# A change to a kernel

A Trainium2 kernel in raw Bass. Each change is traced through the code before it is run; then its result is given, and at the end why.

## The inputs

From the reference program:

~~~python
kernel_name = 'mk_gnn_resnorm_d2_gnn_r8_558a12'
~~~

The reference program's inputs, by name, type and shape:

~~~text
x: float32 [6250, 64]
src: int32 [200000]
dst: int32 [200000]
edge_type_50: int32 [200000]
L0_gnn_relation_emb: float32 [50, 64]
L0_gnn_fc_w: float32 [64, 128]
L0_gnn_fc_b: float32 [64]
L1_gnn_initial_weight: float32 [64, 64]
L1_gnn_w_ih: float32 [12288, 4096]
L1_gnn_w_hh: float32 [12288, 4096]
L1_gnn_b_ih: float32 [12288]
L1_gnn_b_hh: float32 [12288]
~~~

## The kernel

This version passes the check below. Parts that the changes do not touch are left out, as marked.

~~~python
from contextlib import ExitStack
import concourse.bass as bass
from concourse import mybir
ALU = mybir.AluOpType
ACT = mybir.ActivationFunctionType
AX = mybir.AxisListType.X
F32 = mybir.dt.float32
BF16 = mybir.dt.bfloat16
I32 = mybir.dt.int32
P = 128
NODES = 125
BIG = float(2.0 ** 100)
# ... lines 13 to 15 left out
KT = 4
GE = KT * P
def ds(start, n):
    return bass.ds(start, n)
def loop(eng, lo, hi, step=1):
    return eng.bass.Fori(lo, hi, step, engines=(eng.engine,), hint_back_edge=True)
def wait(eng, sem, value):
    if isinstance(value, int) and value <= 0:
        return
    eng.wait_ge(sem, value)
def wait_pool(pool, tick, sem, value):
    if isinstance(value, int) and value <= 0:
        return
    pool.wait_ge(sem, value)
    pool.sem_inc(tick, 1)
class Chain:
    def __init__(self, eng, sem, tick=None):
        self.eng, self.sem, self.tick, self.base, self.n = eng, sem, tick, 0, 0
# ... lines 34 to 37 left out
    def mark(self, ins):
        self.n += 1
        ins.then_inc(self.sem, 1)
    def sync(self):
        self.eng.wait_ge(self.sem, self.base + self.n)
    def loop(self, hi, step, per, body):
        assert hi % step == 0
        before = self.base + self.n
# ... lines 46 to 50 left out
        self.base, self.n = before + hi * per, 0
BLOCK_BACK = 4
def blocks_from(eng, table, i0, n, top):
    _, v = eng.bass.values_load_multi_w_load_instructions(
        table[0:1, ds(i0 + BLOCK_LEAD - BLOCK_BACK, n + BLOCK_BACK)], engines=(eng.engine,), min_val=0, max_val=top,
        skip_runtime_bounds_check_because="the table is held below the number of blocks")
# ... lines 57 to 60 left out
def pipelined(eng, n, body, table=None, top=0, link=None):
# ... lines 62 to 66 left out
    before = link.base + link.n if link else 0
# ... lines 68 to 73 left out
        link.base, link.n = (n - UNROLL) * PER_GROUP + before, 0
    steps(n, LAG, lambda u: (False, u < 1, u < 2, True))
PER_GROUP = 8
def gnn_kernel(nc, x, src, dst, typ, relT, fc_w, fc_b, w_ih, w_hh, h_col, h_mat, b_ih, b_hh, out):
    N, C = x.shape
    E = src.shape[0]
    R = relT.shape[1]
    NB = N // NODES
    assert NB * NODES == N and NODES <= P and NB % 10 == 0 and NB <= 64
    PS = 125
    ES = E // PS
# ... lines 85 to 88 left out
    NG = -(-NG0 // 8) * 8
    T1 = NG * KT
    MIN_ROUNDS = -(-(-(-E // GE)) // UNROLL)
    NGD = -(-(-(-E // GE)) // 8) * 8
# ... lines 93 to 95 left out
    W = 128
    ONE, SC = C, C + 1
    FLAT = C * C
    KC = FLAT // P
    RC = 3 * FLAT // 512
    PC = KC // 4
# ... lines 102 to 108 stand in the diff
        def sem(name):
# ... lines 110 to 116 stand in the diff
        ident_f = sb("ident_f", [P, P])
        ident_b = sb("ident_b", [P, P], BF16)
        x0 = sb("x0", [P, NB, C])
        p12 = sb("p12", [P, 2 * R])
        group_block = sb("group_block", [P, BLOCK_LEAD + NG], I32)
# ... lines 122 to 132 stand in the diff
        stage_row = sb("stage_row", [PS, 2, 16], I32)
        stage_rec = sb("stage_rec", [PS, 2, 16, 4], I32)
        tick = sem("tick")
        staged = [sem(f"staged{h}") for h in range(2)]
        scattered = [sem(f"scattered{h}") for h in range(2)]
        def stage_scatter(sp, b, h):
            wait(sp, scattered[h], b * 256)
            t0 = b * 32 + h * 16
            sp.dma_start(stage_row[:, h, :], row[:, ds(t0, 16)]).then_inc(staged[h], 16)
            sp.dma_start(stage_rec[:, h].rearrange("p t f -> p (t f)"),
                         rec[:, ds(t0, 16), :].rearrange("p t f -> p (t f)")).then_inc(staged[h], 16)
# ... lines 144 to 149 left out
        with ExitStack() as ph:
            def sb1(name, shape, dt=F32):
                return ph.enter_context(nc.sbuf_tensor(name, shape, dt))
# ... lines 153 to 158 left out
            part_f = sb1("part_f", [P, 1])
            tri = sb1("tri", [P, P])
            ones = sb1("ones", [P, P])
# ... lines 162 to 169 left out
            counts = sb1("counts", [PS, NB])
# ... lines 171 to 173 left out
            base = sb1("base", [PS, NB])
            tot = sb1("tot", [P, NB])
            n_groups_i = sb1("n_groups_i", [P, NB], I32)
# ... lines 177 to 182 stand in the diff
            grp_f = sb1("grp_f", [GP, 4, GE])
            grp_hi = sb1("grp_hi", [GP, 4, GE])
# ... lines 185 to 190 left out
            win_f = sb1("win_f", [P, NGD])
# ... lines 192 to 198 left out
            ps_small = ps1("ps_small", [P, 2, 256])
# ... lines 200 to 212 left out
            hot_rdy, hot_used = sem1("hot_rdy"), sem1("hot_used")
# ... lines 214 to 300 left out
            @block.tensor
            def _(pe):
# ... lines 303 to 309 stand in the diff
                    pe.wait_ge(grp_rdy, v + 1)
                    wait(pe, tp_used, i - 1)
                    pe.transpose(ps_t[:, i % 2, 0:GP], grp_f[:, c, k * P:(k + 1) * P] if v == 0 else
                                 grp_hi[:, c, k * P:(k + 1) * P], ident_f[0:GP, 0:GP]).then_inc(tp_rdy, 1)
                pe.wait_ge(h_ld, 16)
                def chunk(k, s, tile=None):
                    for pc in range(PC):
                        pe.wait_ge(piece_ld[pc % RING], k * (PC // RING * 16) + (pc // RING + 1) * 16)
                        if pc == 0:
                            wait(pe, gate_cp, k - 1)
                        for q in range(4):
                            kc = pc * 4 + q
                            mm = pe.matmul(ps_gate[:, s, :], lhsT=h_sb[:, kc:kc + 1], rhs=ring[:, pc % RING, q, :],
# ... lines 323 to 354 left out
            def _(dve):
                link = Chain(dve, dv, dtick1)
                def block_of(to, nodes):
# ... lines 358 to 362 left out
                dve.memset(gb[:], 0.0)
                link.mark(dve.memset(blank[:], 0))
# ... lines 365 to 371 stand in the diff
                link(dve.tensor_copy(part_f[:], part_i[:]))
                link.mark(dve.tensor_scalar(ident_f[:], iota_f[:, 0:P], part_f[:], None, ALU.is_equal))
# ... lines 374 to 377 left out
                dve.sem_inc(const_rdy, 1)
# ... lines 379 to 407 left out
                    def add():
                        link.mark(dve.tensor_tensor(pos[:, t], pos[:, t], cum[:, (b - 1) % 2, 0:w], ALU.add))
# ... lines 410 to 454 left out
                link(dve.tensor_scalar(sw_f[:], end_group[:, NB - 1:NB], float(UNROLL - 1), None, ALU.add))
                link(dve.tensor_copy(n_extra[:], sw_f[:]))
# ... lines 457 to 462 stand in the diff
                link(dve.scalar_tensor_tensor(out=grp_f[:], in0=grp_hi[:], scalar=float(NB), in1=grp_hi[:],
# ... lines 464 to 468 left out
                dve.sem_inc(lim_rdy, 1)
# ... lines 470 to 500 left out
        acc = sb("acc", [P, NB, C + 1])
# ... lines 502 to 507 stand in the diff
            def __init__(self, ph, tag, src, rhs, k, cols, ready):
                self.src, self.rhs, self.k, self.cols, self.ready = src, rhs, k, cols, ready
                self.turned = ph.enter_context(nc.sbuf_tensor(f"turned_{tag}", [P, 2, 4, P], F32))
                self.ps_e = ph.enter_context(nc.psum_tensor(f"ps_e_{tag}", [P, 2, 4, P], F32))
                self.ps_a = ph.enter_context(nc.psum_tensor(f"ps_a_{tag}", [P, 2, 4, P], F32))
                self.turned_rdy, self.copied, self.made, self.taken = (
                    ph.enter_context(nc.semaphore(f"{n}_{tag}")) for n in ("turned_rdy", "copied", "made", "taken"))
            def tensor(self, pe):
                def product(i, lo, hi):
                    pe.wait_ge(self.copied, i + 1)
                    wait(pe, self.taken, i - 1)
                    for b in range(lo, hi):
                        mm = pe.matmul(self.ps_a[:, i % 2, b - lo, 0:self.cols], lhsT=self.turned[0:self.k, i % 2, b - lo, :],
# ... lines 521 to 566 left out
            def sync(self, sp):
                for half, (lo, hi) in enumerate(((0, half_cut), (half_cut, NB))):
                    sp.wait_ge(self.tab_rdy, half + 1)
                    sp.dma_start(tab_d[self.hop][lo * NODES:hi * NODES].rearrange("(b p) w -> p b w", p=NODES),
                                 tab[0:NODES, lo:hi, :]
                                 ).then_inc(self.tab_st, 16)
                sp.wait_ge(self.tab_st, 32)
        with ExitStack() as ph:
# ... lines 575 to 587 left out
            ps_p = ph.enter_context(nc.psum_tensor("ps_p", [P, 3, 128], F32))
# ... lines 589 to 594 left out
            def _(sp):
                with loop(sp, HIDDEN // 32, ES // 32) as b:
                    for h in range(2):
                        stage_scatter(sp, b, h)
            @block.gpsimd
            def _(pool):
                with loop(pool, HIDDEN // 32, ES // 32) as b:
                    for h in range(2):
                        scatter(pool, b, h)
                for h in range(2):
                    pool.wait_ge(scattered[h], ES // 32 * 256)
            @block.tensor
            def _(pe):
                pe.wait_ge(fc_ld, 48)
                pe.matmul(ps_p[0:C, 0, 0:R], lhsT=fcw[:, 0:C], rhs=rel[:], start=True, stop=True)
                pe.matmul(ps_p[0:C, 1, 0:R], lhsT=fcw[:, C:2 * C], rhs=rel[:], start=True, stop=True)
                pe.matmul(ps_p[C:C + 1, 2, 0:R], lhsT=fcb[:], rhs=rel[:], start=True, stop=True).then_inc(p_rdy, 1)
                tables.tensor(pe)
# ... lines 613 to 642 left out
            def _(act):
# ... lines 644 to 655 left out
                act.wait_ge(n_rdy, 1)
                act.activation(nn[:], nn[:], ACT.Tanh).then_inc(t_rdy, 1)
# ... lines 658 to 678 stand in the diff
            def wide(v):
                return v[:, lo:hi].unsqueeze(2).broadcast_to([P, hi - lo, C])
# ... lines 681 to 694 left out
        for hop in range(2):
            with ExitStack() as ph:
# ... lines 697 to 708 left out
                            def _(pe):
                                tables.tensor(pe)
                            @block.scalar
                            def _(act):
                                norm_root(act, 1, *halves[0])
                                tables.scalar(act, {3: lambda: norm_root(act, 2, *halves[1])})
# ... lines 715 to 724 left out
                            def _(sp):
                                tables.sync(sp)
# ... lines 727 to 757 left out
                with nc.Block() as block:
# ... lines 759 to 793 left out
                        def spread(g, p):
                            wait(pe, score_rdy, g + 1)
                            wait(pe, masked_rdy, g - 1)
                            for k in range(KT):
                                mm = pe.transpose(ps_s[:, p, k * P:(k + 1) * P],
                                                  score[:, p, k:k + 1].broadcast_to([P, P]), ident_f[:])
                            mm.then_inc(s_spread, 1)
# ... lines 801 to 872 left out
                    def _(dve):
                        link = Chain(dve, dvh)
                        def body(i, u, stages, block_of):
# ... lines 876 to 924 left out
                            if c:
# ... lines 926 to 930 left out
                                dve.scalar_tensor_tensor(out=sums_of, in0=ps_g[:, q, 0:C + 1], scalar=alpha[:, q, 1:2],
                                                         in1=kept[:, q, :], op0=ALU.mult, op1=ALU.add
                                                         ).then_inc(added, 1)
                        n = live(dve) * UNROLL
                        pipelined(dve, n, body, group_block, NB - 1, link)
                        dve.wait_ge(added, n)
                        dve.sem_inc(dtick, 1)
        with ExitStack() as ph:
            def sbl(name, shape, dt=F32):
                return ph.enter_context(nc.sbuf_tensor(name, shape, dt))
            def psl(name, shape, dt=F32):
                return ph.enter_context(nc.psum_tensor(name, shape, dt))
# ... lines 943 to 956 stand in the diff
                    return v[:, lo:hi].unsqueeze(2).broadcast_to([P, hi - lo, C])
                link(dve.tensor_reduce(mean[:, lo:hi], x0[:, lo:hi], AX, ALU.add))
# ... lines 959 to 962 left out
                dve.tensor_scalar(var[:, lo:hi], var[:, lo:hi], 1.0 / C, 1e-5, ALU.mult, ALU.add).then_inc(var_rdy, 1)
# ... lines 964 to 966 left out
            def root(act, n, lo=0, hi=NB):
# ... lines 968 to 974 stand in the diff
                    def _(dve):
                        link = Chain(dve, dvy)
                        left = iter(range(len(cuts4)))
                        def take_next():
                            i = next(left, None)
                            if i is not None:
                                times_w.take(dve, lambda lo, hi, ps: dve.tensor_tensor(
                                    y[:, lo:hi, :], ps, dis[:, lo:hi].unsqueeze(2).broadcast_to([P, hi - lo, C]), ALU.mult), i)
                        def weave(takes):
                            spare = iter(range(takes))
# ... lines 985 to 989 left out
                        for n, (lo, hi) in enumerate(halves):
                            finish(dve, weave(2) if n else link, 3 + n, lo, hi)
                            step = weave(len(cuts4) // 2 - 3) if n else link
# ... lines 993 to 1001 stand in the diff
                        root(act, 1, *halves[0])
                        times_w.scalar(act, then={2: lambda: norm_root(act, 4, *halves[1]),
                                                  len(cuts4) // 2: lambda: root(act, 2, *halves[1])})
                    @block.tensor
                    def _(pe):
# ... lines 1007 to 1034 stand in the diff
                                     x0[0:NODES, lo:hi, :]).then_inc(out_st, 16)
                    sp.wait_ge(out_st, 32)
                @block.gpsimd
# ... lines 1038 to 1109 stand in the diff
                        layernorm(dve, link, 3 + n, lo, hi)
# ... lines 1111 to 1116 stand in the diff
    import numpy as np
    import concourse.bacc as bacc
# ... lines 1119 to 1138 left out
~~~

## The check

Each version is built for the chip and then run in the instruction-level simulator with its race detector on. The run must end, and the outputs must be finite and agree with the reference within bounds. A version can fail by a data race, a semaphore race, a deadlock, NaN or inf, wrong values, a read of memory that it has not written, or a refusal by the build. The simulator fills memory that was never written with NaN and refuses most reads of bytes that still belong to an earlier tile.

## Change 1, to the kernel above

~~~diff
--- before.py
+++ after.py
@@ -102,7 +102,18 @@
     RING = 4
     K_HIST = 2 * (RC // 3)
     HISTS = (TD - 8) // (2 * RC - K_HIST) // 8 * 8
-    AB = 2 * NB + 2
+    PA = 64
+    JG = PA * ES // GE
+    assert JG * GE == PA * ES and JG % 8 == 0
+    ITS = (NGD - JG) // 8
+    LC = -(-(PA * ES // P + NB) // P)
+    LG_IT = -(-(PA * ES // P + NB) // (KT * ITS))
+    LT_IT = LG_IT * KT
+    LT = LT_IT * ITS
+    assert LT <= LC * P and LG_IT % 3 == 0 and LT_IT % 12 == 0
+    WIN = 4
+    SLOTS = NB + WIN - 1
+    B_LO, B_DST = 200, 30000
     with ExitStack() as ctx:
         def sb(name, shape, dt=F32):
             return ctx.enter_context(nc.sbuf_tensor(name, shape, dt))
@@ -110,7 +121,10 @@
             return ctx.enter_context(nc.semaphore(name))
         rec_d = nc.dram_tensor("rec_d", (P * T1, 4), I32).ap()
         tab_d = [nc.dram_tensor(f"tab{h}_d", (N, W), F32).ap() for h in range(2)]
-        y_d = nc.dram_tensor("y_d", (N, C), F32).ap()
+        y_d = nc.dram_tensor("y_d", (N, 3 * C), BF16).ap()
+        tile_d = nc.dram_tensor("tile_d", (T1 + 1, 2 * P), F32).ap()
+        list_lo_d = nc.dram_tensor("list_lo_d", (LC * P, P), BF16).ap()
+        list_tab_d = nc.dram_tensor("list_tab_d", (2, LC * P), I32).ap()
         gate_d = nc.dram_tensor("gate_d", (2 * RC, 512), F32).ap()
         iota_f = sb("iota_f", [P, 512])
         iota_b = sb("iota_b", [P, 256], BF16)
@@ -122,11 +136,14 @@
         n_extra = sb("n_extra", [P, 1], I32)
         window0 = sb("window0", [P, NGD], I32)
         n_sweeps = sb("n_sweeps", [P, 1], I32)
+        list_tile = sb("list_tile", [P, LC], I32)
+        list_blk = sb("list_blk", [P, LC], I32)
         rel_dst = sb("rel_dst", [P, NGD, KT])
         src_cols = sb("src_cols", [P, NGD, KT], I32)
         dis = sb("dis", [P, NB])
         weight = sb("weight", [P, C])
         const_rdy = sem("const_rdy")
+        landed_y = [sem(f"landed_y{i}") for i in range(4)]
         rec_e = sb("rec_e", [P, T1, 4], I32)
         rec = rec_e[0:PS, 0:ES, :]
         row = sb("row", [PS, ES], I32)
@@ -177,6 +194,13 @@
             n_groups = sb1("n_groups", [P, NB])
             end_group = sb1("end_group", [P, NB])
             gb = sb1("gb", [P, NG])
+            n_tiles = sb1("n_tiles", [P, NB])
+            end_tile = sb1("end_tile", [P, NB])
+            tile_off = sb1("tile_off", [P, NB])
+            list_no = sb1("list_no", [P, LC])
+            list_t = sb1("list_t", [P, LC])
+            list_b = sb1("list_b", [P, LC])
+            list_add = sb1("list_add", [P, LC])
             blank = sb1("blank", [P, 32, 4], I32)
             grp_dst = sb1("grp_dst", [GP, 4, GE], I32)
             grp_src = sb1("grp_src", [GP, 4, GE], I32)
@@ -303,7 +327,8 @@
                 pe.wait_ge(const_rdy, 1)
                 pe.wait_ge(cnt_rdy, 1)
                 pe.matmul(ps_small[0:PS, 0, 0:NB], lhsT=tri[0:PS, 0:PS], rhs=counts[:], start=True, stop=True)
-                pe.matmul(ps_small[:, 1, 0:NB], lhsT=ones[0:PS, :], rhs=counts[:], start=True, stop=True
+                pe.matmul(ps_small[:, 1, 0:NB], lhsT=ones[0:PS, :], rhs=counts[:], start=True, stop=True)
+                pe.matmul(ps_small[:, 1, 64:64 + NB], lhsT=ones[0:PA, :], rhs=counts[0:PA, :], start=True, stop=True
                           ).then_inc(pre_rdy, 1)
                 for i in range(2 * 4 * KT):
                     v, c, k = i // (4 * KT), i // KT % 4, i % KT
@@ -365,7 +390,8 @@
                 link.sync()
                 dve.memset(blank[:, :, 0], PAD_LO).then_inc(blank_rdy, 2)
                 dve.memset(x0[:], 0.0).then_inc(x_ld, 1)
-                link(dve.memset(rec[:, :, 3], 0))
+                link.mark(dve.memset(rec_e[0:PA, 0:ES, 3], 1))
+                link(dve.memset(rec_e[PA:PS, 0:ES, 3], 0))
                 dve.wait_ge(iota_rdy, 2)
                 dve.tensor_copy(iota_b[:], iota_i[:, 0:256])
                 dve.tensor_copy(iota_f[:], iota_i[:])
@@ -457,6 +483,31 @@
                 link(dve.tensor_scalar(n_extra[:], n_extra[:], 3, None, ALU.logical_shift_right))
                 link(dve.tensor_copy(sw_f[:], n_extra[:]))
                 link(dve.tensor_scalar(n_extra[:], sw_f[:], -float(MIN_ROUNDS), None, ALU.add))
+                link(dve.tensor_scalar(n_tiles[:], ps_small[:, 1, 64:64 + NB], float(P - 1), None, ALU.add))
+                link(dve.tensor_copy(n_groups_i[:], n_tiles[:]))
+                link(dve.tensor_scalar(n_groups_i[:], n_groups_i[:], 7, None, ALU.logical_shift_right))
+                link(dve.tensor_copy(n_tiles[:], n_groups_i[:]))
+                link(dve.tensor_tensor_scan(end_tile[:], ones[:, 0:NB], n_tiles[:], 0.0, ALU.mult, ALU.add))
+                link(dve.tensor_tensor(tile_off[:], end_group[:], n_groups[:], ALU.subtract))
+                link(dve.scalar_tensor_tensor(out=tile_off[:], in0=tile_off[:], scalar=float(KT), in1=n_tiles[:],
+                                              op0=ALU.mult, op1=ALU.add))
+                link(dve.tensor_tensor(tile_off[:], tile_off[:], end_tile[:], ALU.subtract))
+                link(dve.tensor_scalar(list_no[:], iota_f[:, 0:LC], float(P), part_f[:], ALU.mult, ALU.add))
+                link(dve.tensor_scalar(list_t[:], list_no[:], tile_off[:, 0:1], None, ALU.add))
+                link(dve.memset(list_b[:], 0.0))
+                link(dve.tensor_tensor(n_tiles[:, 0:NB - 1], tile_off[:, 1:NB], tile_off[:, 0:NB - 1], ALU.subtract))
+                link(dve.memset(n_tiles[:, NB - 1:NB], 2.0 ** 17))
+                def listed(b0, n):
+                    for b in range(n):
+                        end = end_tile[:, ds(b0 + b, 1)]
+                        link.mark(dve.tensor_scalar(list_add[:], list_no[:], end, n_tiles[:, ds(b0 + b, 1)],
+                                                    ALU.is_ge, ALU.mult))
+                        link(dve.scalar_tensor_tensor(out=list_b[:], in0=list_no[:], scalar=end, in1=list_b[:],
+                                                      op0=ALU.is_ge, op1=ALU.add))
+                        link(dve.tensor_tensor(list_t[:], list_t[:], list_add[:], ALU.add))
+                link.loop(NB, 10, 3, listed)
+                link.mark(dve.tensor_scalar(list_tile[:], list_t[:], float(T1), None, ALU.min))
+                link(dve.tensor_scalar(list_blk[:], list_b[:], float(NB - 1), None, ALU.min))
                 block_of(grp_dst[:], grp_dst[:])
                 link(dve.tensor_copy(grp_hi[:], grp_dst[:]))
                 link(dve.tensor_reduce(lowest[:], grp_hi[:], AX, ALU.min))
@@ -502,6 +553,10 @@
         m_run = sb("m_run", [P, NB])
         inv = sb("inv", [P, NB])
         a_split = sb("a_split", [P, NB, 3, R], BF16)
+        list_rel = sb("list_rel", [P, LC, P])
+        wins = sb("wins", [P, 2, P], BF16)
+        wins_list = sb("wins_list", [P, WIN * P], BF16)
+        node_a = sb("node_a", [P, 1])
         cuts4 = [(b, min(b + 4, NB)) for b in range(0, NB, 4)]
         half_cut = cuts4[len(cuts4) // 2][0]
         class Project:
@@ -658,21 +713,136 @@
                 tables.scalar(act)
                 tables.sync(act)
         with ExitStack() as ph:
-            rec_ld = ph.enter_context(nc.semaphore("rec_ld"))
+            def sbr(name, shape, dt=F32):
+                return ph.enter_context(nc.sbuf_tensor(name, shape, dt))
+            def semr(name):
+                return ph.enter_context(nc.semaphore(name))
+            CHUNKS = T1 // P
+            assert CHUNKS * P == T1 and CHUNKS % 2 == 0
+            only_lo = sbr("only_lo", [P, T1])
+            only_dst = sbr("only_dst", [P, T1])
+            by_tile = sbr("by_tile", [P, CHUNKS, 2, P])
+            no_tile = sbr("no_tile", [1, 2 * P])
+            listed = sbr("listed", [P, LC, 2, P])
+            blk_i = sbr("blk_i", [P, LC, P], I32)
+            blk_f = sbr("blk_f", [P, LC, P])
+            blk_in = sbr("blk_in", [P, LC, P])
+            rel_t = sbr("rel_t", [P, LC, P])
+            lo_b = sbr("lo_b", [P, LC, P], BF16)
+            first = sbr("first", [P, LC])
+            last = sbr("last", [P, LC])
+            shift = sbr("shift", [P, LC])
+            reach = sbr("reach", [P, 1])
+            sweeps_f = sbr("sweeps_f", [P, 2])
+            sweeps_i = sbr("sweeps_i", [P, 1], I32)
+            first_i = sbr("first_i", [P, LC], I32)
+            ps_tile = ph.enter_context(nc.psum_tensor("ps_tile", [P, 2, 4, P], F32))
+            ps_rel = ph.enter_context(nc.psum_tensor("ps_rel", [P, 2, 4, P], F32))
+            ps_reach = ph.enter_context(nc.psum_tensor("ps_reach", [P, 512], F32))
+            rec_ld, to_turn, turned_rdy, kept_rdy, to_store, tile_st, list_ld, list_st, dvr = map(semr, (
+                "rec_ld", "to_turn", "turned_rdy", "kept_rdy", "to_store", "tile_st", "list_ld", "list_st", "dvr"))
             block = ph.enter_context(nc.Block())
             @block.sync
             def _(sp):
                 sp.dma_start(rec_e[:].rearrange("p t f -> p (t f)"), rec_d.rearrange("(p t) f -> p (t f)", p=P)
                              ).then_inc(rec_ld, 16)
+                sp.wait_ge(to_store, 1)
+                sp.dma_start(tile_d[T1:T1 + 1], no_tile[:]).then_inc(tile_st, 16)
+                sp.wait_ge(kept_rdy, CHUNKS // 2)
+                sp.dma_start(tile_d[0:T1].rearrange("(c p) e -> p c e", p=P), by_tile[:].rearrange("p c v e -> p c (v e)")
+                             ).then_inc(tile_st, 16)
+                sp.wait_ge(to_store, 2)
+                sp.dma_start(list_lo_d.rearrange("(c p) e -> p c e", p=P), lo_b[:]).then_inc(list_st, 16)
+                sp.wait_ge(to_store, 3)
+                for j, v in enumerate((list_blk, first_i)):
+                    sp.dma_start(list_tab_d[j].rearrange("(c p) -> p c", p=P), v[:], allow_slow_non_contiguous=True
+                                 ).then_inc(list_st, 16)
+                sp.wait_ge(list_st, 48)
+            @block.gpsimd
+            def _(pool):
+                pool.wait_ge(tile_st, 32)
+                for c in range(LC):
+                    pool.indirect_dma_start(
+                        out=listed[:, c].rearrange("p v e -> p (v e)"), out_offset=None, in_=tile_d,
+                        in_offset=bass.IndirectOffsetOnAxis(ap=list_tile[:, c:c + 1], axis=0)).then_inc(list_ld, 16)
+            @block.tensor
+            def _(pe):
+                pe.wait_ge(to_turn, 2)
+                for r in range(CHUNKS // 2):
+                    wait(pe, kept_rdy, r - 1)
+                    for i in range(4):
+                        c = 2 * r + i // 2
+                        mm = pe.transpose(ps_tile[:, r % 2, i, :], (only_lo, only_dst)[i % 2][:, c * P:(c + 1) * P], ident_f[:])
+                    mm.then_inc(turned_rdy, 1)
+                pe.wait_ge(to_turn, 3)
+                for r in range(-(-LC // 4)):
+                    for c in range(r * 4, min(r * 4 + 4, LC)):
+                        mm = pe.transpose(ps_rel[:, r % 2, c % 4, :], rel_t[:, c, :], ident_f[:])
+                    mm.then_inc(turned_rdy, 1)
+                pe.wait_ge(to_turn, 4)
+                pe.transpose(ps_reach[:, 0:P], reach[:].broadcast_to([P, P]), ident_f[:]).then_inc(turned_rdy, 1)
             @block.vector
             def _(dve):
+                link = Chain(dve, dvr)
+                dve.memset(no_tile[:], 0.0).then_inc(to_store, 1)
+                link(dve.memset(wins[:], -2.0 ** 20))
+                for j in range(2):
+                    link.mark(dve.tensor_scalar(wins[:, j, 0:NODES], iota_f[:, 0:NODES], float(j * NODES), None, ALU.add))
+                link.mark(dve.tensor_scalar(wins_list[:], iota_f[:, 0:WIN * P], -float(WIN * P // 2), None, ALU.add))
+                link.sync()
                 dve.wait_ge(rec_ld, 16)
+                dve.scalar_tensor_tensor(out=only_lo[:], in0=rec_e[:, :, 3], scalar=-float(B_LO), in1=rec_e[:, :, 0],
+                                         op0=ALU.mult, op1=ALU.add).then_inc(to_turn, 1)
+                dve.scalar_tensor_tensor(out=only_dst[:], in0=rec_e[:, :, 3], scalar=-float(B_DST), in1=rec_e[:, :, 1],
+                                         op0=ALU.mult, op1=ALU.add).then_inc(to_turn, 1)
                 dve.tensor_copy(dst_e[:], rec_e[:, :, 1])
                 dve.tensor_copy(lo_e[:], rec_e[:, :, 0])
+                junk = rel_t[:, 0, :]
+                link(dve.tensor_tensor(junk, ident_f[:], iota_f[:, 0:P], ALU.mult))
+                link(dve.tensor_reduce(node_a[:], junk.rearrange("p (a n) -> p a n", a=1), AX, ALU.add))
+                link(dve.tensor_scalar(node_a[:], node_a[:], -float(B_LO), None, ALU.add))
+                dve.wait_ge(list_ld, LC * 16)
+                dve.tensor_copy(lo_b[:], listed[:, :, 0, :]).then_inc(to_store, 1)
+                scale = 2.0 ** 14 / NODES
+                link(dve.tensor_scalar(blk_f[:], listed[:, :, 1, :], float(B_DST), None, ALU.add))
+                link(dve.tensor_scalar(blk_i[:], blk_f[:], scale, 64.0, ALU.mult, ALU.add))
+                link(dve.tensor_scalar(blk_i[:], blk_i[:], 14, None, ALU.logical_shift_right))
+                link(dve.tensor_copy(blk_f[:], blk_i[:]))
+                link.mark(dve.tensor_reduce(first[:], blk_f[:], AX, ALU.min))
+                link.mark(dve.scalar_tensor_tensor(out=blk_in[:], in0=blk_f[:], scalar=float(NB), in1=blk_f[:],
+                                                   op0=ALU.is_lt, op1=ALU.mult))
+                link(dve.scalar_tensor_tensor(out=rel_t[:], in0=blk_f[:], scalar=float(P - NODES), in1=listed[:, :, 1, :],
+                                              op0=ALU.mult, op1=ALU.add))
+                link.mark(dve.tensor_reduce(last[:], blk_in[:], AX, ALU.max))
+                link(dve.tensor_scalar(first[:], first[:], float(NB - 1), None, ALU.min))
+                link.mark(dve.tensor_scalar(shift[:], first[:], float(P), float(WIN * P // 2 - B_DST), ALU.mult, ALU.add))
+                link.mark(dve.tensor_copy(first_i[:], first[:]))
+                link(dve.tensor_tensor(last[:], last[:], first[:], ALU.subtract))
+                dve.sem_inc(to_store, 1)
+                dve.tensor_tensor(rel_t[:], rel_t[:], shift[:].unsqueeze(2).broadcast_to([P, LC, P]), ALU.subtract
+                                  ).then_inc(to_turn, 1)
+                dve.tensor_reduce(reach[:], last[:], AX, ALU.max).then_inc(to_turn, 1)
+                link(dve.tensor_copy(sweeps_f[:, 0:1], n_sweeps[:]))
+                for r in range(-(-LC // 4)):
+                    dve.wait_ge(turned_rdy, CHUNKS // 2 + r + 1)
+                    n = min(4, LC - r * 4)
+                    link.mark(dve.tensor_copy(list_rel[:, r * 4:r * 4 + n, :], ps_rel[:, r % 2, 0:n, :]))
+                dve.wait_ge(turned_rdy, CHUNKS // 2 + -(-LC // 4) + 1)
+                link(dve.tensor_reduce(sweeps_f[:, 1:2], ps_reach[:, 0:P].rearrange("p (a n) -> p a n", a=1), AX, ALU.max))
+                link(dve.tensor_scalar(sweeps_f[:, 1:2], sweeps_f[:, 1:2], 0.0, None, ALU.max))
+                link(dve.tensor_copy(sweeps_i[:], sweeps_f[:, 1:2]))
+                link(dve.tensor_scalar(sweeps_i[:], sweeps_i[:], 2, None, ALU.logical_shift_right))
+                link(dve.tensor_copy(sweeps_f[:, 1:2], sweeps_i[:]))
+                link(dve.tensor_scalar(sweeps_f[:, 1:2], sweeps_f[:, 1:2], 1.0, None, ALU.add))
+                link(dve.tensor_tensor(n_sweeps[:], sweeps_f[:, 0:1], sweeps_f[:, 1:2], ALU.max))
             @block.scalar
             def _(act):
                 act.wait_ge(rec_ld, 16)
                 act.activation(typ_e[:], rec_e[:, :, 2], ACT.Copy)
+                for r in range(CHUNKS // 2):
+                    act.wait_ge(turned_rdy, r + 1)
+                    act.activation(by_tile[:, 2 * r:2 * r + 2].rearrange("p c v e -> p (c v) e"), ps_tile[:, r % 2], ACT.Copy
+                                   ).then_inc(kept_rdy, 1)
         norm_sq, norm_rdy = sem("norm_sq"), sem("norm_rdy")
         halves = ((0, half_cut), (half_cut, NB))
         def finish(dve, step, n, lo, hi):
@@ -943,14 +1113,28 @@
             def seml(name):
                 return ph.enter_context(nc.semaphore(name))
             y = sbl("y", [P, NB, C])
-            total = sbl("total", [P, AB, C])
+            y_rest = sbl("y_rest", [P, NB, C])
+            y_parts = rec_e[:].rearrange("p t f -> p (t f)").bitcast(BF16)[:, 0:NB * 3 * C].rearrange(
+                "p (b j c) -> p b j c", b=NB, j=3)
             cen = acc[:, :, 0:C]
             ssq = tab[:, :, 0:C]
             mean = sbl("mean", [P, NB])
             var = sbl("var", [P, NB])
-            rows = sbl("y_rows", [P, 4, KT, C])
+            rows = sbl("y_rows", [P, 4, KT, 3, C], BF16)
             stage_idx = sbl("stage_src", [P, 2, 16], I32)
-            near = sbl("near", [P, 2, KT, 2 * NODES])
+            near = a_split[:].rearrange("p b j r -> p (b j r)")[:, 0:2 * KT * 2 * P].rearrange(
+                "p (u k n) -> p u k n", u=2, k=KT)
+            spare = rec_e[:].rearrange("p t f -> p (t f)").bitcast(BF16)[:, NB * 3 * C:]
+            list_lo = spare[:, 0:3 * GE].rearrange("p (b e) -> p b e", b=3)
+            from_node = spare[:, 3 * GE:6 * GE].rearrange("p (b e) -> p b e", b=3)
+            zero_b = spare[:, 6 * GE:7 * GE]
+            got = spare[:, 7 * GE:7 * GE + 12 * C].rearrange("p (b j c) -> p b j c", b=4, j=3)
+            to_node = sbl("to_node", [P, 4, WIN * P], BF16)
+            list_tab = sbl("list_tab", [1, 2, LC * P], I32)
+            slot_f = sbl("slot_f", [1, LC * P])
+            slot_up = sbl("slot_up", [1, LC * P])
+            win_f = sbl("win_slot_f", [P, NGD])
+            win_up = sbl("win_slot_up", [P, NGD])
             var_rdy, sd_rdy = seml("var_rdy"), seml("sd_rdy")
             def layernorm(dve, link, n, lo=0, hi=NB):
                 def wide(v):
@@ -968,7 +1152,7 @@
                 act.wait_ge(var_rdy, n)
                 act.activation(var[:, lo:hi], var[:, lo:hi], ACT.Sqrt).then_inc(sd_rdy, 1)
             with ExitStack() as st:
-                x_rdy, y_rdy, y_st, dvy = map(seml, ("x_rdy", "y_rdy", "y_st", "dvy"))
+                x_rdy, parts_rdy, y_st, tab_in, dvy = map(seml, ("x_rdy", "parts_rdy", "y_st", "tab_in", "dvy"))
                 times_w = Project(st, "y", x0, weight, C, C, x_rdy)
                 with nc.Block() as block:
                     @block.vector
@@ -993,9 +1177,20 @@
                             step(dve.tensor_tensor(x0[:, lo:hi], x0[:, lo:hi], tab[:, lo:hi, 0:C], ALU.add))
                             layernorm(dve, step, n + 1, lo, hi)
                             dve.sem_inc(x_rdy, 1)
-                        for i in cuts4:
-                            take_next()
-                        dve.memset(total[:], 0.0)
+                        for n, (lo, hi) in enumerate(halves):
+                            for i in cuts4 if n else cuts4[:len(cuts4) // 2]:
+                                take_next()
+                            dve.wait_ge(times_w.taken, len(cuts4) // 2 if n == 0 else len(cuts4))
+                            v = y[:, lo:hi]
+                            for j in range(2):
+                                link(dve.tensor_copy(y_parts[:, lo:hi, j, :], v))
+                                link(dve.tensor_tensor(y_rest[:, lo:hi], v, y_parts[:, lo:hi, j, :], ALU.subtract))
+                                v = y_rest[:, lo:hi]
+                            dve.tensor_copy(y_parts[:, lo:hi, 2, :], v).then_inc(parts_rdy, 1)
+                        dve.memset(zero_b, 0.0)
+                        dve.wait_ge(tab_in, 16)
+                        link(dve.tensor_copy(slot_f[:], list_tab[:, 1, :]))
+                        link(dve.tensor_copy(win_f[:], window0[:]))
                     @block.scalar
                     def _(act):
                         norm_root(act, 3, *halves[0])
@@ -1007,28 +1202,44 @@
                         times_w.tensor(pe)
                     @block.sync
                     def _(sp):
+                        sp.dma_start(list_tab[:].rearrange("a j t -> a (j t)"),
+                                     list_tab_d.rearrange("j t -> (j t)").rearrange("(a t) -> a t", a=1)).then_inc(tab_in, 16)
                         for half, (lo, hi) in enumerate(halves):
-                            sp.wait_ge(times_w.taken, len(cuts4) // 2 if half == 0 else len(cuts4))
-                            sp.dma_start(y_d[lo * NODES:hi * NODES].rearrange("(b p) w -> p b w", p=NODES), y[0:NODES, lo:hi, :]
-                                         ).then_inc(y_st, 16)
+                            sp.wait_ge(parts_rdy, half + 1)
+                            sp.dma_start(y_d[lo * NODES:hi * NODES].rearrange("(b p) w -> p b w", p=NODES),
+                                         y_parts[0:NODES, lo:hi].rearrange("p b j c -> p b (j c)")).then_inc(y_st, 16)
                         sp.wait_ge(y_st, 32)
-            ps_g = psl("ps_gy", [P, 2, 512])
-            near_rdy, summed, added, tick, dvl, fin_rdy, out_st = map(seml, (
-                "near_rdy", "summed_y", "added_y", "tick_y", "dvl", "fin_rdy", "out_st"))
+            ps_all = psl("ps_all", [P, 8 * 512])
+            ps_total = ps_all[:].rearrange("p (s c) -> p s c", c=C)
+            ps_got = ps_all[:, 7 * 512:7 * 512 + 6 * C]
+            assert SLOTS * C <= 7 * 512
+            (near_rdy, summed, tick, dvl, fin_rdy, out_st, hot_rdy, gathered, got_rdy, win_rdy, spread_out,
+             tab_new) = map(seml, ("near_rdy", "summed_y", "tick_y", "dvl", "fin_rdy", "out_st", "hot_rdy_y",
+                                   "gathered", "got_rdy", "win_rdy", "spread_out", "tab_new"))
             staged = [seml(f"staged_y{h}") for h in range(2)]
-            landed = [seml(f"landed_y{i}") for i in range(4)]
-            dtick_l = seml("dtick_l")
+            landed = landed_y
+            lo_in = [seml(f"list_lo_in{i}") for i in range(3)]
             AHEAD = 5
+            NP = NGD - JG
+            LG = LT // KT
+            pool_after = {q * (LT_IT // 2) // 8 - 1: q for q in range(1, 8)}
             with nc.Block() as block:
                 @block.sync
                 def _(sp):
                     sweeps = sp.value_load(n_sweeps[0:1, 0:1], min_val=1, max_val=NB // 2 + 1)
+                    def list_rows(w, it, m):
+                        n = w * LG + it * LG_IT + m
+                        wait_pool(sp, tick, hot_rdy, n + 1)
+                        sp.dma_start(list_lo[:, m % 3, :], list_lo_d.rearrange("(g k) e -> g (k e)", k=KT)[ds(it * LG_IT + m, 1), :]
+                                     .broadcast_to([P, GE])).then_inc(lo_in[m % 3], 16)
                     with loop(sp, 0, sweeps) as w:
-                        with loop(sp, 0, NGD // 8) as it:
+                        with loop(sp, 0, ITS) as it:
                             for h in range(2):
-                                sp.wait_ge(summed, w * NGD + it * 8 + (h * 4 - 4 + AHEAD))
-                                sp.dma_start(stage_idx[:, h, :], src_cols[:, ds(it * 8 + h * 4, 4), :]
+                                wait_pool(sp, tick, summed, w * NP + it * 8 + (h * 4 - 4 + AHEAD))
+                                sp.dma_start(stage_idx[:, h, :], src_cols[:, ds(it * 8 + (JG + h * 4), 4), :]
                                              .rearrange("p g k -> p (g k)")).then_inc(staged[h], 16)
+                                for m in range(5) if h == 0 else range(5, LG_IT):
+                                    list_rows(w, it, m)
                     for n, (lo, hi) in enumerate(halves):
                         sp.wait_ge(fin_rdy, n + 1)
                         sp.dma_start(out[lo * NODES:hi * NODES].rearrange("(b p) c -> p b c", p=NODES),
@@ -1038,72 +1249,141 @@
                 def _(pool):
                     sweeps = pool.value_load(n_sweeps[0:1, 0:1], min_val=1, max_val=NB // 2 + 1)
                     with loop(pool, 0, sweeps) as w:
-                        with loop(pool, 0, NGD // 8) as it:
+                        with loop(pool, 0, ITS) as it:
                             for h in range(2):
-                                f0 = w * NGD + it * 8 + h * 4
+                                f0 = w * NP + it * 8 + h * 4
                                 wait_pool(pool, tick, summed, f0 - 3 + AHEAD)
-                                wait_pool(pool, tick, staged[h], (w * (NGD // 8) + it) * 16 + 16)
+                                wait_pool(pool, tick, staged[h], (w * ITS + it) * 16 + 16)
                                 for g in range(4):
                                     if g:
                                         wait_pool(pool, tick, summed, f0 + g - 3 + AHEAD)
                                     for k in range(KT):
                                         j = g * KT + k
                                         pool.indirect_dma_start(
-                                            out=rows[:, g, k, :], out_offset=None, in_=y_d,
+                                            out=rows[:, g, k].rearrange("p j c -> p (j c)"), out_offset=None, in_=y_d,
                                             in_offset=bass.IndirectOffsetOnAxis(ap=stage_idx[:, h, j:j + 1], axis=0)
                                         ).then_inc(landed[g], 16)
                 @block.tensor
                 def _(pe):
                     pe.sem_inc(summed, AHEAD)
+                    pe.sem_inc(gathered, 6)
+                    pe.sem_inc(spread_out, 4)
                     sweeps = pe.value_load(n_sweeps[0:1, 0:1], min_val=1, max_val=NB // 2 + 1)
+                    for b in range(7):
+                        pe.matmul(ps_all[:, b * 512:(b + 1) * 512], lhsT=zero_b[:, 0:P], rhs=zero_b, start=True, stop=True,
+                                  skip_group_check=True)
+                    def load(table, start, n, top):
+                        _, v = pe.bass.values_load_multi_w_load_instructions(
+                            table[0:1, ds(start, n)], engines=(pe.engine,), min_val=0, max_val=top,
+                            skip_runtime_bounds_check_because="the table is held below the number of blocks")
+                        return v
+                    def gather(w, it, i, blocks):
+                        f = w * (LT // 2) + it * (LT_IT // 2) + i
+                        if i % 2 == 0:
+                            pe.wait_ge(hot_rdy, w * LG + it * LG_IT + (i // 2 + 4))
+                        pe.wait_ge(got_rdy, f + 1)
+                        for j in range(2):
+                            k = (2 * i + j) % KT
+                            mm = pe.matmul(ps_got[:, j * 3 * C:(j + 1) * 3 * C],
+                                           lhsT=from_node[:, i // 2 % 3, k * P:(k + 1) * P],
+                                           rhs=y_parts[:, ds(blocks[k], 1)].rearrange("p b j c -> p (b j c)"),
+                                           start=True, stop=True, skip_group_check=True)
+                        mm.then_inc(gathered, 1)
+                    def spread(w, it, i, slots):
+                        f = w * (LT // 2) + it * (LT_IT // 2) + i
+                        pe.wait_ge(got_rdy, f + 2)
+                        for j in (2 * i, 2 * i + 1):
+                            pe.wait_ge(win_rdy, w * LT + it * LT_IT + (j + 1))
+                            for k in range(WIN):
+                                for s in range(3):
+                                    mm = pe.matmul(ps_total[:, ds(slots[j % KT] + k, 1), :].rearrange("p a c -> p (a c)"),
+                                                   lhsT=to_node[:, j % 4, k * P:(k + 1) * P], rhs=got[:, j % 4, s, :],
+                                                   start=False, stop=(s == 2), skip_group_check=True)
+                            mm.then_inc(spread_out, 1)
+                    def pool_group(w, it, q, slot):
+                        f, u = w * NP + it * 8 + q, q % 4
+                        pe.wait_ge(landed[u], (w * NP + it * 8 + (q - u)) * 16 + 64)
+                        pe.wait_ge(near_rdy, f + 1)
+                        for j in range(2):
+                            for k in range(KT):
+                                for s in range(3):
+                                    mm = pe.matmul(ps_total[:, ds(slot + j, 1), :].rearrange("p a c -> p (a c)"),
+                                                   lhsT=near[:, u % 2, k, j * P:(j + 1) * P], rhs=rows[:, u, k, s, :],
+                                                   start=False, stop=(s == 2), skip_group_check=True)
+                        mm.then_inc(summed, 1)
                     with loop(pe, 0, sweeps) as w:
-                        with loop(pe, 0, NGD - 3, 4) as i0:
-                            for u in range(4):
-                                f = w * NGD + i0 + u
-                                pe.wait_ge(landed[u], (w * NGD + i0) * 16 + 64)
-                                pe.wait_ge(near_rdy, f + 1)
-                                pe.wait_ge(added, f - 1 + AHEAD)
-                                for j in range(2):
-                                    for k in range(KT):
-                                        mm = pe.matmul(ps_g[0:NODES, u % 2, j * C:(j + 1) * C],
-                                                       lhsT=near[:, u % 2, k, j * NODES:(j + 1) * NODES],
-                                                       rhs=rows[:, u, k, :], start=(k == 0), stop=(k == KT - 1))
-                                mm.then_inc(summed, 1)
+                        wait_pool(pe, tick, tab_new, w + 1)
+                        with loop(pe, 0, ITS) as it:
+                            pool_slot = load(window0, it * 8 + JG, 8, NB - 1)
+                            blocks = load(list_tab[:, 0], it * LT_IT, KT, NB - 1)
+                            gather(w, it, 0, blocks)
+                            pool_group(w, it, 0, pool_slot[0])
+                            for i in range(LT_IT // 2):
+                                if i % 2 == 0:
+                                    slots = load(list_tab[:, 1], it * LT_IT + 2 * i, KT, NB - 1)
+                                if i + 1 < LT_IT // 2:
+                                    if (i + 1) % 2 == 0:
+                                        blocks = load(list_tab[:, 0], it * LT_IT + 2 * (i + 1), KT, NB - 1)
+                                    gather(w, it, i + 1, blocks)
+                                spread(w, it, i, slots)
+                                if i in pool_after:
+                                    pool_group(w, it, pool_after[i], pool_slot[pool_after[i]])
                 @block.vector
                 def _(dve):
                     link = Chain(dve, dvl)
-                    dve.sem_inc(added, AHEAD)
+                    dve.sem_inc(hot_rdy, 3)
+                    dve.sem_inc(tab_new, 1)
                     sweeps = dve.value_load(n_sweeps[0:1, 0:1], min_val=1, max_val=NB // 2 + 1)
-                    def windows(i, f, u):
-                        dve.wait_ge(summed, f - 1 + AHEAD)
+                    def from_nodes(w, it, m):
+                        n = w * LG + it * LG_IT + m
+                        dve.wait_ge(lo_in[m % 3], (w * ITS + it) * (LG_IT // 3 * 16) + (m // 3 * 16 + 16))
+                        dve.wait_ge(gathered, n * 2 + 2)
+                        dve.tensor_scalar(from_node[:, m % 3, :], list_lo[:, m % 3, :], node_a[:], None, ALU.is_equal
+                                          ).then_inc(hot_rdy, 1)
+                    def to_nodes(w, it, j):
+                        dve.wait_ge(spread_out, w * LT + it * LT_IT + (j + 1))
+                        dve.tensor_scalar(to_node[:, j % 4, :], wins_list[:],
+                                          list_rel[:].rearrange("p c t -> p (c t)")[:, ds(it * LT_IT + j, 1)], None, ALU.is_equal
+                                          ).then_inc(win_rdy, 1)
+                    def windows(w, it, q):
+                        dve.wait_ge(summed, w * NP + it * 8 + (q - 1 + AHEAD))
                         for k in range(KT):
-                            ins = dve.tensor_scalar(near[:, u % 2, k, :], iota_f[:, 0:2 * NODES], rel_dst[:, ds(i, 1), k],
-                                                    None, ALU.is_equal)
+                            ins = dve.tensor_scalar(near[:, q % 2, k, :], wins[:].rearrange("p j n -> p (j n)"),
+                                                    rel_dst[:, ds(it * 8 + (JG + q), 1), k], None, ALU.is_equal)
                         ins.then_inc(near_rdy, 1)
-                    def add(i, f, w, u):
-                        first = dve.value_load(window0[0:1, ds(i, 1)], min_val=0, max_val=NB - 1)
-                        t = total[0:NODES, ds(first + w * 2, 2), :]
-                        dve.wait_ge(summed, f + 1 + AHEAD)
-                        dve.wait_ge(added, f + AHEAD)
-                        dve.tensor_tensor(t, t, ps_g[0:NODES, u % 2, 0:2 * C].rearrange("p (j c) -> p j c", j=2), ALU.add).then_inc(added, 1)
                     with loop(dve, 0, sweeps) as w:
-                        f0 = w * NGD
-                        windows(0, f0, 0)
-                        for u in range(1, 4):
-                            windows(u, f0 + u, u)
-                            add(u - 1, f0 + u - 1, w, u - 1)
-                        with loop(dve, 4, NGD - 3, 4) as i0:
-                            for u in range(4):
-                                windows(i0 + u, f0 + i0 + u, u)
-                                add(i0 + u - 1, f0 + i0 + (u - 1), w, u - 1)
-                        add(NGD - 1, f0 + NGD - 1, w, 3)
-                        dve.tensor_scalar(rel_dst[:], rel_dst[:], -2.0 * NODES, None, ALU.add).then_inc(dvl, 1)
-                        dve.wait_ge(dvl, w + 1)
-                        dve.sem_inc(dtick_l, 1)
-                    link.base = sweeps
+                        with loop(dve, 0, ITS) as it:
+                            from_nodes(w, it, 0)
+                            windows(w, it, 0)
+                            for j in range(LT_IT):
+                                if j % KT == 1 and j // KT + 1 < LG_IT:
+                                    from_nodes(w, it, j // KT + 1)
+                                to_nodes(w, it, j)
+                                if j % 2 and j // 2 in pool_after:
+                                    windows(w, it, pool_after[j // 2])
+                        dve.wait_ge(spread_out, w * LT + (LT + 4))
+                        dve.wait_ge(summed, w * NP + (NP + AHEAD))
+                        link.base = w * 9
+                        link.n = 0
+                        link.mark(dve.tensor_scalar(rel_dst[:], rel_dst[:], -2.0 * NODES, None, ALU.add))
+                        link.mark(dve.tensor_scalar(list_rel[:], list_rel[:], -float(WIN * P), None, ALU.add))
+                        link.mark(dve.tensor_scalar(slot_f[:], slot_f[:], float(WIN), None, ALU.add))
+                        link(dve.tensor_scalar(win_f[:], win_f[:], 2.0, None, ALU.add))
+                        link.mark(dve.tensor_scalar(slot_up[:], slot_f[:], float(NB), -float(NB), ALU.is_ge, ALU.mult))
+                        link(dve.tensor_scalar(win_up[:], win_f[:], float(NB), -float(NB), ALU.is_ge, ALU.mult))
+                        link.mark(dve.tensor_tensor(slot_f[:], slot_f[:], slot_up[:], ALU.add))
+                        link(dve.tensor_tensor(win_f[:], win_f[:], win_up[:], ALU.add))
+                        dve.tensor_copy(list_tab[:, 1, :], slot_f[:])
+                        link(dve.tensor_copy(window0[:], win_f[:]))
+                        dve.sem_inc(tab_new, 1)
+                        dve.sem_inc(tick, 1)
+                    link.base, link.n = sweeps * 9, 0
+                    link(dve.tensor_tensor(y[:, 0:WIN - 1], y[:, 0:WIN - 1], ps_total[:, NB:SLOTS, :], ALU.add))
                     for n, (lo, hi) in enumerate(halves):
                         v = y[:, lo:hi]
-                        link(dve.tensor_tensor(v, v, total[:, lo:hi, :], ALU.add))
+                        for b, e in zip([lo, *range(lo // 8 * 8 + 8, hi, 8)], [*range(lo // 8 * 8 + 8, hi, 8), hi]):
+                            link.mark(dve.tensor_tensor(y[:, b:e], y[:, b:e], ps_total[:, b:e, :], ALU.add))
+                        link.sync()
                         link(dve.tensor_tensor(v, v, dis[:, lo:hi].unsqueeze(2).broadcast_to([P, hi - lo, C]), ALU.mult))
                         link(dve.scalar_tensor_tensor(out=x0[:, lo:hi], in0=v, scalar=0.0, in1=x0[:, lo:hi],
                                                       op0=ALU.max, op1=ALU.add))
@@ -1111,6 +1391,16 @@
                         dve.sem_inc(fin_rdy, 1)
                 @block.scalar
                 def _(act):
+                    act.sem_inc(got_rdy, 1)
+                    sweeps = act.value_load(n_sweeps[0:1, 0:1], min_val=1, max_val=NB // 2 + 1)
+                    with loop(act, 0, sweeps) as w:
+                        with loop(act, 0, ITS) as it:
+                            for i in range(LT_IT // 2):
+                                f = w * (LT // 2) + it * (LT_IT // 2) + i
+                                act.wait_ge(gathered, f + 7)
+                                act.wait_ge(spread_out, f * 2 + 2)
+                                act.activation(got[:, 2 * (i % 2):2 * (i % 2) + 2].rearrange("p b j c -> p (b j c)"), ps_got,
+                                               ACT.Copy).then_inc(got_rdy, 1)
                     for n, (lo, hi) in enumerate(halves):
                         root(act, 3 + n, lo, hi)
 def kernel(**inputs):
~~~

### Trace

1. The hunks in the diff's order.
 - Constants: PA=64, JG, ITS, LC, LG_IT, LT, WIN=4, SLOTS=NB+3, with asserts.
 - DRAM: `y_d` becomes [N,3C] BF16; `tile_d`, `list_lo_d`, `list_tab_d` are new.
 - Persistent: `list_tile`, `list_blk`, semaphores `landed_y`.
 - First phase: small tiles, a third matmul into `ps_small[:, 1, 64:64+NB]`, field 3 of `rec_e` set to 1 on partitions 0–63, a tile-list computation.
 - Second: `list_rel`, `wins`, `wins_list`, `node_a`.
 - Record phase: transposes through `ps_tile`, `ps_rel`, `ps_reach`; `tile_d` written and gathered back; `n_sweeps` rewritten.
 - Last phase: `y_parts`, `list_lo`, `from_node`, `zero_b`, `got` over `rec_e`, `near` over `a_split`, `ps_all` over all PSUM, new loops on five engines.

2. `ps_small` is [P,2,256] fp32, 2 KiB, one bank. Does the third `start=True` damage the first two results? The Trainium skill's PSUM page says such a matmul clears bits over the bank, not data, and none of the three accumulates. With NB≤64, columns 64..64+NB stay inside the 256. `pre_rdy` moves to the last matmul.

3. Tile list. `tile_off` = (end_group−n_groups)·KT + n_tiles − end_tile, the first tile less the first list number. `n_tiles[:, 0:NB-1]` then receives the differences, so `list_t` steps to the next block's offset at each `list_no >= end`. The last entry 2^17 drives spare entries above T1, and `min T1` sends them to the zero row of `tile_d`, which has T1+1 rows. `listed` makes three marks per block, matching `link.loop(NB, 10, 3, ...)`. Whether position k of a block lies in tile k//128 rests on left-out lines.

4. Record phase. `to_turn` reaches 2 after both `only_*`, 3 after `rel_t`, 4 after `reach`; PE waits match. Could PE overwrite `ps_tile[r%2]` too soon? Round 2 waits `kept_rdy`≥1, the copy of round 0. `ps_rel` has no reuse wait; this matters only if LC>8. `to_store` is 1 after `no_tile`, 2 after `lo_b`, 3 after `first_i` and the link behind it. Pool waits `tile_st`≥32, both stores landed; DVE waits `list_ld`≥LC·16.

5. Values. A listed edge carries lo−200 and dst−30000. `blk` is (dst·131.072+64)>>14: dst 124 gives 16317>>14=0, dst 125 gives 16448>>14=1. `rel_t−shift` = dst+3·blk−128·first−256, compared with `wins_list` from −256 to 255, exact in bf16. Records with field 3 zero give block 240 or more, out of reach of the 512-per-sweep step at these sweep counts. `last` uses only blocks below NB, so the lists need reach//4+1 sweeps, and `n_sweeps` is the max of this and its former value. lo−200 is also exact in bf16.

6. PSUM. `SLOTS*C <= 3584` keeps totals in banks 0–6, `ps_got` in bank 7. At C=64, which `KC`, `RING=4` and `SC<W` suggest, a slot is 256 B and eight fill a bank, so no output crosses. Are sums started properly? Seven zero matmuls with `start=True` cover all 128 partitions and 512 columns; later ones use `start=False` and add. No other `start=True` enters those banks.

7. Gather ring. Gather f waits `got_rdy`≥f+1: ACT's initial 1 plus copies 0..f−1, so bank 7 is free. ACT waits `gathered`≥f+7: initial 6 plus gathers 0..f. It writes `got` half i%2 after `spread_out`≥2f+2: initial 4 plus pairs 0..f−2. For f=2 that is 6, pair 0 finished. LT_IT//2 is even, so the parity continues between iterations.

8. `from_node[m%3]`: DVE waits `gathered`≥2n+2; n=3 needs 8, two gathers, exactly chunk 0. `list_lo`: SP waits `hot_rdy`≥n+1; n=3 needs 4, initial 3 plus `from_nodes` 0. Each `lo_in` has one DMA in flight. `to_node[j%4]`: j=4 needs `spread_out`≥5, tile 0 done. Spread waits `win_rdy`≥j+1. LG_IT%3 and LT_IT%12 hold the slots across iterations.

9. Pool part. Gather of group f waits `summed`≥f+2: initial 5 and f−3 groups, so `rows` slot f−4 is free. `landed[u]` wants (f−u)·16+64, four DMAs of 16 per group. `near` waits `summed`≥f+4, meaning group f−2 finished. `stage_idx` half waits for groups through base−5, its previous users.

10. A cycle? PE issues gather i+1 before spread i; it needs copy i, which needs spread i−2. `from_nodes(m)` sits at j=4m−3, before PE's gather 2m, whose predecessor is spread 2m−2. `windows(q)` follows `to_nodes(2i+1)`, while PE's `pool_group(q)` follows spread i. SP posts list rows 5 onward after a wait for all groups of the former iteration, already done. No cycle closes.

11. Sweep end. DVE waits `spread_out`≥(w+1)LT+4 and `summed`≥(w+1)NP+5, so PE's loads of `list_tab` and `window0` are over. Nine marks match `w*9`. Is the unmarked copy to `list_tab` covered? The skill's VectorE queue is strict FIFO, and the next copy's completion is waited before `tab_new`; PE waits `tab_new`≥w+1. Slots wrap below NB, and `slot+3` ends at NB+2, inside SLOTS; a wrapped window matches no node.

12. Views. `y_parts` and the rest need NB·3C+7·512+12C bf16 in `rec_e`, and `near` needs 2048 from `a_split`; T1 rests on NG0, in left-out lines. One-hot matmuls now contract rows 125–127 of `y_parts` as well: `y` is written on all partitions, `x0` starts at zero on all. The left-out lines decide finiteness of `dis` and `tab` there. `zero_b` is written in the preceding block, and the memory was filled as `rec_e`.

13. Final reads. DVE adds `ps_total` in runs of at most eight slots, one bank each, after both waits; neither PE nor ACT touches PSUM then. `y` receives three bf16 parts, about fp32 precision, from the take of `times_w.taken`.

14. Weighed: no fault follows from the printed lines. The riskiest new access is ACT's copy from bank 7 against PE's next gather, closed by `got_rdy`≥f+1. Residual risk lies in view sizes and rows 125–127. The forecast is a pass.

Verdict before the run: it passes the check (chance of passing: 73 in 100).

### Result

The version passed the check.

## Why change 1 passed

A near version failed with a data race:

~~~text
PsumBankConflict: PSUM bank conflict (core 0): PE WRITE(ps_all) and the earlier Activation READ(ps_all) both use PSUM bank 7, partitions 0-31, and nothing orders them: the earlier instruction is Activation instruction #4692 and engine PE is only synchronized with Activation instructions through #4690.
Prior Instruction I-15112 : ACT Activation wait:S[spread_out]>=R[Activation_tmp_15109] out=[dt.bfloat16@rec_e_set+13376:[[14336, 128], [1, 192]]] in=[dt.float32@ps_all_set+3584:[[4096, 128], [1, 192]], 0, 1, 0] func=ActivationFunctionType.Copy  update:S[got_rdy]++1
[cut]
~~~

From that version to this one (the hunks that bear on the fault; 6 others are left out):

~~~diff
--- before.py
+++ after.py
@@ -1212,6 +1212,6 @@
             ps_all = psl("ps_all", [P, 8 * 512])
             ps_total = ps_all[:].rearrange("p (s c) -> p s c", c=C)
-            ps_got = [ps_all[:, o:o + 3 * C] for o in (SLOTS * C, 7 * 512, 7 * 512 + 3 * C)]
-            assert SLOTS * C + 3 * C <= 7 * 512
+            ps_got = ps_all[:, 7 * 512:7 * 512 + 6 * C]
+            assert SLOTS * C <= 7 * 512
             (near_rdy, summed, tick, dvl, fin_rdy, out_st, hot_rdy, gathered, got_rdy, win_rdy, spread_out,
              tab_new) = map(seml, ("near_rdy", "summed_y", "tick_y", "dvl", "fin_rdy", "out_st", "hot_rdy_y",
@@ -1278,23 +1278,27 @@
                             skip_runtime_bounds_check_because="the table is held below the number of blocks")
                         return v
-                    def gather(w, it, j, block_of):
-                        f = w * LT + it * LT_IT + j
-                        if j % KT == 0:
-                            pe.wait_ge(hot_rdy, w * LG + it * LG_IT + (j // KT + 4))
+                    def gather(w, it, i, blocks):
+                        f = w * (LT // 2) + it * (LT_IT // 2) + i
+                        if i % 2 == 0:
+                            pe.wait_ge(hot_rdy, w * LG + it * LG_IT + (i // 2 + 4))
                         pe.wait_ge(got_rdy, f + 1)
-                        k = j % KT
-                        pe.matmul(ps_got[j % 3], lhsT=from_node[:, j // KT % 3, k * P:(k + 1) * P],
-                                  rhs=y_parts[:, ds(block_of, 1)].rearrange("p b j c -> p (b j c)"), start=True, stop=True,
-                                  skip_group_check=True).then_inc(gathered, 1)
-                    def spread(w, it, j, slot):
-                        f = w * LT + it * LT_IT + j
-                        pe.wait_ge(got_rdy, f + 4)
-                        pe.wait_ge(win_rdy, f + 1)
-                        for k in range(WIN):
-                            for s in range(3):
-                                mm = pe.matmul(ps_total[:, ds(slot + k, 1), :].rearrange("p a c -> p (a c)"),
-                                               lhsT=to_node[:, j % 4, k * P:(k + 1) * P], rhs=got[:, j % 3, s, :],
-                                               start=False, stop=(s == 2), skip_group_check=True)
-                        mm.then_inc(spread_out, 1)
+                        for j in range(2):
+                            k = (2 * i + j) % KT
+                            mm = pe.matmul(ps_got[:, j * 3 * C:(j + 1) * 3 * C],
+                                           lhsT=from_node[:, i // 2 % 3, k * P:(k + 1) * P],
+                                           rhs=y_parts[:, ds(blocks[k], 1)].rearrange("p b j c -> p (b j c)"),
+                                           start=True, stop=True, skip_group_check=True)
+                        mm.then_inc(gathered, 1)
+                    def spread(w, it, i, slots):
+                        f = w * (LT // 2) + it * (LT_IT // 2) + i
+                        pe.wait_ge(got_rdy, f + 2)
+                        for j in (2 * i, 2 * i + 1):
+                            pe.wait_ge(win_rdy, w * LT + it * LT_IT + (j + 1))
+                            for k in range(WIN):
+                                for s in range(3):
+                                    mm = pe.matmul(ps_total[:, ds(slots[j % KT] + k, 1), :].rearrange("p a c -> p (a c)"),
+                                                   lhsT=to_node[:, j % 4, k * P:(k + 1) * P], rhs=got[:, j % 4, s, :],
+                                                   start=False, stop=(s == 2), skip_group_check=True)
+                            mm.then_inc(spread_out, 1)
                     def pool_group(w, it, q, slot):
                         f, u = w * NP + it * 8 + q, q % 4
@@ -1389,14 +1392,14 @@
                 @block.scalar
                 def _(act):
-                    act.sem_inc(got_rdy, 3)
+                    act.sem_inc(got_rdy, 1)
                     sweeps = act.value_load(n_sweeps[0:1, 0:1], min_val=1, max_val=NB // 2 + 1)
                     with loop(act, 0, sweeps) as w:
                         with loop(act, 0, ITS) as it:
-                            for j in range(LT_IT):
-                                f = w * LT + it * LT_IT + j
-                                act.wait_ge(gathered, f + 13)
-                                act.wait_ge(spread_out, f + 2)
-                                act.activation(got[:, j % 3].rearrange("p j c -> p (j c)"), ps_got[j % 3], ACT.Copy
-                                               ).then_inc(got_rdy, 1)
+                            for i in range(LT_IT // 2):
+                                f = w * (LT // 2) + it * (LT_IT // 2) + i
+                                act.wait_ge(gathered, f + 7)
+                                act.wait_ge(spread_out, f * 2 + 2)
+                                act.activation(got[:, 2 * (i % 2):2 * (i % 2) + 2].rearrange("p b j c -> p (b j c)"), ps_got,
+                                               ACT.Copy).then_inc(got_rdy, 1)
                     for n, (lo, hi) in enumerate(halves):
                         root(act, 3 + n, lo, hi)
~~~

The place most easily broken is bank 7, which PE fills and ACT empties. `ps_got` is one 6·C = 384-column region in that bank (the near version's printed 192-wide read gives C = 64). PE's gather f waits `pe.wait_ge(got_rdy, f + 1)`; with `act.sem_inc(got_rdy, 1)` this means copies 0..f−1 have finished. ACT's copy f waits `gathered` ≥ f+7, six initial plus gathers 0..f. So the two engines alternate.

In the near version, `ps_got` had three slots, two of them in bank 7, at 7·512 = 3584 and at 3776. `act.sem_inc(got_rdy, 3)` with the same wait `f + 1` ordered gather f only behind copies 0..f−3, protecting its own slot and not its neighbour. The message names an ACT read at `ps_all_set+3584`, slot 1, and PE synchronized with ACT only through #4690 while the read is #4692. The PE write is likely the next gather, into 3776; the cut message does not print its address.

The rule is in the message and in the Trainium skill's PSUM page: TensorE and ScalarE may not touch one bank and quadrant at once, disjoint columns included. The page puts this on the chip as `PSUM_COLLISION`; no run of this kernel on the chip is shown.

The trace in hindsight. The forecast was right. Step 7 decided it: `got_rdy`≥f+1 is "ACT's initial 1 plus copies 0..f−1, so bank 7 is free", which recounts correctly and is the line missing in force from the near version. Step 6 placed `ps_got` alone in bank 7, away from the totals and their `start=False` sums. The last sentence of step 13 misnames a tile: `y` is an fp32 tile that `take_next` fills, and its three bf16 parts are written to `y_parts`. Steps 3 and 12 left tile positions, T1 and the finiteness of rows 125–127 to unprinted lines; the pass settles these for this input in the simulator.

To carry over. When several PSUM slots of a ring share one bank, check that the semaphore credit orders a write behind the other engine's reads of every slot in that bank, not only of the slot being reused.
